# A change to a kernel

A Trainium2 kernel in raw Bass. Each change is traced through the code before it is run; then its result is given, and at the end why.

## The inputs

From the reference program:

~~~python
kernel_name = 'mk_seq_postln_d1_jaxref_r8_1cb8d7'
~~~

The reference program's inputs, by name, type and shape:

~~~text
L0_attn_hidden_states: float32 [4, 256, 256]
L0_attn_ln_w: float32 [256]
L0_attn_ln_b: float32 [256]
L0_attn_W_in: float32 [256, 1288]
L0_attn_dt_bias: float32 [8]
L0_attn_A_log: float32 [8]
L0_attn_D: float32 [8]
L0_attn_norm_w: float32 [512]
L0_attn_W_out: float32 [512, 256]
L0_attn_fc1_w: float32 [256, 1024]
L0_attn_fc1_b: float32 [1024]
L0_attn_fc2_w: float32 [1024, 256]
L0_attn_fc2_b: float32 [256]
L0_ffn_w_fc: float32 [640, 256]
L0_ffn_w_proj: float32 [256, 640]
~~~

## The kernel

This version passes the check below. Parts that the changes do not touch are left out, as marked.

~~~python
import concourse.bass as bass
from concourse import mybir
from contextlib import ExitStack
P = 128
D = 256
KD = D // P
T = 1024
NT = T // P
SEQS = 4
SL = T // SEQS
HALF = T // 2
TPH = HALF // P
NH = 8
HD = 64
GROUPS = 2
REP = NH // GROUPS
DI = NH * HD
KI = DI // P
F1 = 1024
KF = F1 // P
H2 = 640
KH = H2 // P
HP = (KH + 1) // 2
XD = GROUPS * HD + NH
WX = XD + GROUPS * HD
EPS = 1e-5
RING = 6
FSLOTS = 3
PAIRS = REP
ESLOTS = 4
BLK = SL + P
def tensor_order():
    def pair(s, i):
        return [("G", s, i, 0), ("G", s, i, 1)]
    def sums_of_decays(s):
        return [("CB", s, i) for i in range(PAIRS)]
    def ternary_up(s):
        return [("FF1", s, m) for m in range(HP)]
    def ternary_down(s):
        return [("FF2", s)]
    order = [("T", 0, 0), ("T", 0, 1)]
    for h in range(2):
        s0, s1 = 2 * h, 2 * h + 1
        if h == 0:
            order += [("XD", h, 0), ("XD", h, 1)]
        order += [("XT", h)] + [("AM",)] * (h == 0) + [("BT", h)]
        order += [("C", h, i) for i in range(PAIRS)] + [("Z", h, i) for i in range(PAIRS)]
        order += [("FC1", h, 0), ("FC1", h, 1), ("CUMS", h), ("CUMT", h), ("FC1", h, 2), ("FC1", h, 3)]
        order += sums_of_decays(s0) + pair(s0, 0) + [("FC1", h, 4)] + pair(s0, 1) + [("FC1", h, 5), ("SCAN", s0, 0)]
        order += pair(s0, 2) + [("FC1", h, 6), ("SCAN", s0, 1)] + pair(s0, 3) + [("FC1", h, 7), ("SCAN", s0, 2)]
        order += sums_of_decays(s1) + [("SCAN", s0, 3)] + pair(s1, 0) + [("DOWN", s0, 0)] + pair(s1, 1)
        order += [("OUT", s0, 0), ("SS", s0), ("SCAN", s1, 0), ("DOWN", s0, 1), ("OUT", s0, 1)]
        if h == 0:
            order += [("T", 1, 0), ("T", 1, 1)] + pair(s1, 2) + [("SCAN", s1, 1)] + pair(s1, 3)
            order += [("SCAN", s1, 2), ("XD", 1, 0), ("XD", 1, 1), ("SCAN", s1, 3)]
            order += [("DOWN", s1, 0), ("DOWN", s1, 1), ("OUT", s1, 0), ("SS", s1), ("OUT", s1, 1)]
        else:
            order += [("X1T", 0)] + pair(s1, 2) + [("SCAN", s1, 1)] + ternary_up(0) + pair(s1, 3)
            order += [("X1T", 1), ("SCAN", s1, 2)] + ternary_down(0) + ternary_up(1) + [("SCAN", s1, 3)]
            order += [("X1T", 2)] + ternary_down(1) + [("DOWN", s1, 0), ("DOWN", s1, 1)]
            order += [("OUT", s1, 0), ("SS", s1), ("OUT", s1, 1)]
    order += ternary_up(2) + ternary_down(2) + [("X1T", 3)] + ternary_up(3) + ternary_down(3)
    return order
def psum_plan():
    alloc, filled = [], []
    for step in tensor_order():
        kind = step[0]
        if kind == "DOWN":
            alloc.append(("FW",) + step[1:])
        elif kind == "OUT":
            filled.append(("FW",) + step[1:])
        elif kind == "FF2":
            alloc += [step + (0,), step + (1,)]
            filled += [step + (0,), step + (1,)]
        elif kind != "SCAN":
            alloc.append(step)
            filled.append(step)
    return alloc, filled
def block_kernel(nc: bass.Bass, x, w_xdb, w_c, w_z, fc1, fc2, w_out, q_fc, q_proj, cols, rows, b2, out):
    f32, f32r = mybir.dt.float32, mybir.dt.float32r
    ALU = mybir.AluOpType
    ACT = mybir.ActivationFunctionType
    AX = mybir.AxisListType
    alloc, filled = psum_plan()
    BANK = {n: i % RING for i, n in enumerate(alloc)}
    USE = {n: i // RING for i, n in enumerate(alloc)}
    DONE = {n: i + 1 for i, n in enumerate(filled)}
    f_uses = [("T", 0, 0), ("T", 0, 1)] + [("FC1", 0, m) for m in range(KF)] + [("T", 1, 0), ("T", 1, 1)]
    f_uses += [("FC1", 1, m) for m in range(KF)] + [("FF1", s, m) for s in range(SEQS) for m in range(HP)]
    FUSE = {n: i for i, n in enumerate(f_uses)}
    F_SPLITS = [n for n in f_uses if n[0] != "FC1"]
    hi_uses = []
    for h in range(2):
        hi_uses += [("BT", h)] + [("C", h, i) for i in range(PAIRS)] + [("CUMT", h)]
    hi_uses += [("X1T", s) for s in range(SEQS)]
    HI = {n: i + 1 for i, n in enumerate(hi_uses)}
    NORMS = [("first", s) for s in range(SEQS)] + [("second", 0), ("second", 1), ("second", 2), ("third", 0),
                                                   ("third", 1), ("second", 3), ("third", 2), ("third", 3)]
    with ExitStack() as ctx:
        def sb(name, shape, dt=f32):
            return ctx.enter_context(nc.sbuf_tensor(name, shape, dt))
        def sem(name):
            return ctx.enter_context(nc.semaphore(name))
        with nc.sbuf_tensor("q_raw", [P, 2, KD * H2], f32) as q_raw:
            pass
        decay = sb("decay", [P, ESLOTS, 2, BLK])
        with nc.sbuf_tensor("q_below", [P, KD * H2], f32) as q_below:
            pass
        yt_hi, yt_lo = sb("yt_hi", [P, KI, SL], f32r), sb("yt_lo", [P, KI, SL], f32r)
        with nc.sbuf_tensor("stage", [P, 3, F1], f32) as stage:
            pass
        sq = sb("sq", [P, PAIRS, SL])
        xdt = sb("xdt", [P, 2, DI])
        yb = sb("yb", [P, PAIRS, SL])
        with (nc.sbuf_tensor("wx_hi", [P, KD, WX], f32r) as wx_hi, nc.sbuf_tensor("wx_lo", [P, KD, WX], f32r) as wx_lo,
              nc.sbuf_tensor("wc_hi", [P, KD, DI], f32r) as wc_hi, nc.sbuf_tensor("wc_lo", [P, KD, DI], f32r) as wc_lo,
              nc.sbuf_tensor("wz_hi", [P, KD, DI], f32r) as wz_hi, nc.sbuf_tensor("wz_lo", [P, KD, DI], f32r) as wz_lo):
            pass
        h_hi, h_lo = sb("h_hi", [P, 2, KH, SL], f32r), sb("h_lo", [P, 2, KH, SL], f32r)
        sb("w_in_end", [P, 2 * KD * (WX + 2 * DI) - 4 * KH * SL])
        xn = sb("xn", [P, 2, 2, D])
        xs = sb("xs", [P, NT, D])
        feat_hi = sb("feat_hi", [P, KD, HALF], f32r)
        feat_lo = sb("feat_lo", [P, KD, HALF], f32r)
        ftmp = sb("ftmp", [P, FSLOTS, HALF])
        f1_hi, f1_lo = sb("f1_hi", [P, KD, F1], f32r), sb("f1_lo", [P, KD, F1], f32r)
        f2_hi, f2_lo = sb("f2_hi", [P, KF, D], f32r), sb("f2_lo", [P, KF, D], f32r)
        wo_hi, wo_lo = sb("wo_hi", [P, KI, D], f32r), sb("wo_lo", [P, KI, D], f32r)
        q1, q2 = sb("q1", [P, KD, H2], f32r), sb("q2", [P, KH, D], f32r)
        b_hh = sb("b_hh", [P, GROUPS, HALF], f32r)
        b_ll = sb("b_ll", [P, GROUPS, HALF], f32r)
        c_hl = sb("c_hl", [P, GROUPS, PAIRS, HALF], f32r)
        with nc.sbuf_tensor("b2_row", [1, D], f32) as b2_row:
            pass
        xt = sb("xt", [P, HALF])
# ... lines 136 to 163 left out
        banks = [ctx.enter_context(nc.psum_tensor(f"bank{i}", [P, 512], f32)) for i in range(RING)]
        ybank = [ctx.enter_context(nc.psum_tensor(f"ybank{i}", [P, DI], f32)) for i in range(2)]
# ... lines 166 to 183 left out
        x1_ready = sem("x1_ready")
        psum_filled = sem("psum_filled")
        bank_read = [sem(f"bank_read{i}") for i in range(RING)]
        hi_taken = sem("hi_taken")
# ... lines 188 to 211 left out
        def wait_filled(eng, *name):
            eng.wait_ge(psum_filled, DONE[name])
        def wait_split(engine, *name):
            if name[0] == "FC1":
                engine.wait_ge(g_split, name[1] * KF + name[2] + 1)
            else:
                engine.wait_ge(f_split, F_SPLITS.index(name) + 1)
        def wait_read(eng, *name):
            eng.wait_ge(bank_read[BANK[name]], USE[name] + 1)
        def bank(*name):
            return banks[BANK[name]]
        def done_with(*name):
            return bank_read[BANK[name]]
# ... lines 225 to 240 left out
        def staged(u):
            _, k, n = pieces[u]
            return stage[:, u % 3, 0:k * n].rearrange("p (k n) -> p k n", k=k)
        @block.sync
        def _(sp):
            def load_x(s):
                sp.dma_start(xs[:, 2 * s:2 * s + 2, :], x_t[:, 2 * s:2 * s + 2, :]).then_inc(x_in[s], 16)
            def load_w(u):
                sp.dma_start(staged(u), pieces[u][0]).then_inc(w_in[u], 16)
# ... lines 250 to 254 left out
            sp.dma_start(q_raw[:, 0, :].rearrange("p (k n) -> p k n", k=KD),
                         q_fc.rearrange("(k p) n -> p k n", p=P)).then_inc(q_in, 16)
            sp.dma_start(q_raw[:, 1, :].rearrange("p (k n) -> p k n", k=KH),
                         q_proj.rearrange("(k p) n -> p k n", p=P)).then_inc(q_in, 16)
            sp.wait_ge(w_lo, 1)
# ... lines 260 to 273 left out
            sp.wait_ge(stored, 16 * NT)
        @block.tensor
        def _(pe):
            def take(*name):
                if USE[name] > 0:
                    pe.wait_ge(bank_read[BANK[name]], USE[name])
                return banks[BANK[name]]
            def product(dst, lhs, rhs, n, start=True):
                steps = [(a, c, k) for k in range(n) for a, c in ((0, 0), (0, 1), (1, 0))]
                for i, (a, c, k) in enumerate(steps):
                    last = nc.tensor.matmul(dst, lhs(k)[a], rhs(k)[c], start=start and i == 0,
                                            stop=i == len(steps) - 1)
                return last
            def feat(k, c0=0, n=HALF):
                return feat_hi[:, k, c0:c0 + n], feat_lo[:, k, c0:c0 + n]
            def transposes(name, src, t0):
                dst = take(*name)
                for j in range(2):
                    for k in range(KD):
                        last = nc.tensor.transpose(dst[:, k * SL + j * P:k * SL + (j + 1) * P],
                                                   src[:, t0 + j, k * P:(k + 1) * P], ident[:])
                last.then_inc(psum_filled, 1)
            def x_transposes(h, b):
                if h == 0 and b == 0:
                    pe.wait_ge(consts, 1)
                pe.wait_ge(xn_ready, 2 * h + b + 1)
                transposes(("T", h, b), xn[:, b, :, :], 0)
            def token_major_x(h, b):
                wait_split(pe, "T", h, b)
                if h == 0 and b == 0:
                    pe.wait_ge(w_hi, 1)
                    pe.wait_ge(w_lo, 1)
                dst = take("XD", h, b)
                for j in range(2):
                    last = product(dst[:, j * XD:(j + 1) * XD], lambda k, c=(2 * b + j) * P: feat(k, c, P),
                                   lambda k: (wx_hi[:, k, 0:XD], wx_lo[:, k, 0:XD]), KD)
                last.then_inc(psum_filled, 1)
            def feature_major(name, hi, lo, c):
                product(take(*name)[:], lambda k: (hi[:, k, c:c + P], lo[:, k, c:c + P]), feat,
                        KD).then_inc(psum_filled, 1)
            def c_features(h, i):
                if h == 0 and i == 0:
                    pe.wait_ge(w_hi, 2)
                    pe.wait_ge(w_lo, 2)
                feature_major(("C", h, i), wc_hi, wc_lo, i * P)
            def z_features(h, i):
                if h == 0 and i == 0:
                    pe.wait_ge(w_hi, 3)
                    pe.wait_ge(w_lo, 3)
                feature_major(("Z", h, i), wz_hi, wz_lo, i * P)
            def mlp_up(h, m):
                if h == 0 and m == 0:
                    pe.wait_ge(w_hi, 5)
                    pe.wait_ge(w_lo_pool, 2)
                feature_major(("FC1", h, m), f1_hi, f1_lo, m * P)
            def weight_means():
                pe.wait_ge(absum_ready, 2)
                nc.tensor.matmul(take("AM")[:, 0:2], tri1[:, 1, :], absum[:], start=True, stop=True)\
                    .then_inc(psum_filled, 1)
            def sums_by_token(h):
                pe.wait_ge(dt_ready, h + 1)
                tri, one, da = tri1[:, 0, :], tri1[:, 1, :], dtw[:, 7, :, :]
                dst = take("CUMS", h)
                for b in range(2):
                    c = 2 * b * NH
                    nc.tensor.matmul(dst[:, c:c + NH], tri, da[:, 2 * b, :], start=True, stop=True)
                    nc.tensor.matmul(dst[:, c + NH:c + 2 * NH], one, da[:, 2 * b, :], start=True, stop=False)
                    last = nc.tensor.matmul(dst[:, c + NH:c + 2 * NH], tri, da[:, 2 * b + 1, :],
                                            start=False, stop=True)
                last.then_inc(psum_filled, 1)
            def sums_by_head(h):
                da = dtw[:, 7, :, :]
                dst = take("CUMT", h)
                for b in range(2):
                    c = b * SL
                    nc.tensor.matmul(dst[0:NH, c:c + SL], da[:, 2 * b, :], tri1[:].rearrange("p a c -> p (a c)"),
                                     start=True, stop=False)
                    last = nc.tensor.matmul(dst[0:NH, c + P:c + SL], da[:, 2 * b + 1, :], tri1[:, 0, :],
                                            start=False, stop=True)
                last.then_inc(psum_filled, 1)
            def decay_sums(s, i):
                if s % 2 == 0 and i == 0:
                    wait_read(pe, "CUMT", s // 2)
                    if s == 0:
                        pe.wait_ge(sel_ready, 1)
                c0 = (s % 2) * SL
                dst = take("CB", s, i)
                for a in range(2):
                    last = nc.tensor.matmul(dst[:, a * SL:(a + 1) * SL], sel[:, a * REP + i, :],
                                            cumt[:, c0:c0 + SL], start=True, stop=True)
                last.then_inc(psum_filled, 1)
            def scores(s, i, a):
                c0 = (s % 2) * SL
                dst = take("G", s, i, a)
                for key in range(2):
                    keys = slice(c0 + key * P, c0 + (key + 1) * P)
                    queries = slice(c0 + key * P, c0 + SL)
                    place = slice(0, SL) if key == 0 else slice(SL, BLK)
                    nc.tensor.matmul(dst[:, place], b_hh[:, a, keys], c_hl[:, a, i, queries], start=True, stop=False)
                    last = nc.tensor.matmul(dst[:, place], b_ll[:, a, keys], c_hl[:, a, i, queries],
                                            start=False, stop=True)
                last.then_inc(psum_filled, 1)
            def scan(s, i):
                n = s * PAIRS + i
                pe.wait_ge(masked, n + 1)
                if i == 0:
                    pe.wait_ge(xdt_ready, s + 1)
                if i % 2 == 0 and s > 0:
                    pe.wait_ge(y_read, 2 * s + i // 2 - 1)
                for a in range(2):
                    e = decay[:, n % ESLOTS, a, :]
                    head = slice((a * REP + i) * HD, (a * REP + i + 1) * HD)
                    dst = ybank[i // 2][a * HD:(a + 1) * HD, (i % 2) * SL:(i % 2 + 1) * SL]
                    nc.tensor.matmul(dst, xdt[:, 0, head], e[:, 0:SL], start=True, stop=False)
                    last = nc.tensor.matmul(dst[:, P:SL], xdt[:, 1, head], e[:, SL:BLK], start=False, stop=True)
                last.then_inc(y_summed, 1)
            def mlp_down(s, j):
                if s == 0 and j == 0:
                    pe.wait_ge(w_hi, 7)
                    pe.wait_ge(w_lo_pool, 4)
                    pe.wait_ge(b2_ready, 3)
                if j == 0 and s % 2 == 0:
                    wait_split(pe, "FC1", s // 2, KF - 1)
                c = ((s % 2) * 2 + j) * P
                dst = take("FW", s, j)[:, 0:D]
                nc.tensor.matmul(dst, ones_r[:], b2_hl[:], start=True, stop=False)
                product(dst, lambda k: (g_hi[:, k, c:c + P], g_lo[:, k, c:c + P]),
                        lambda k: (f2_hi[:, k, :], f2_lo[:, k, :]), KF, start=False)
            def out_projection(s, j):
                if s == 0 and j == 0:
                    pe.wait_ge(w_hi, 8)
                    pe.wait_ge(w_lo, 4)
                if j == 0:
                    pe.wait_ge(yt_ready, 2 * s + 2)
                product(bank("FW", s, j)[:, D:2 * D],
                        lambda k: (yt_hi[:, k, j * P:(j + 1) * P], yt_lo[:, k, j * P:(j + 1) * P]),
                        lambda k: (wo_hi[:, k, :], wo_lo[:, k, :]), KI).then_inc(psum_filled, 1)
            def square_sums(s):
                pe.wait_ge(sqs_ready, 2 * s + 2)
                dst = take("SS", s)
                for j in range(2):
                    for k in range(2):
                        last = nc.tensor.matmul(dst[:, 2 * j:2 * j + 2], sq[:, 2 * k, j * P:(j + 1) * P], tri1[:, 1, 0:2],
                                                start=k == 0, stop=k == 1)
                last.then_inc(psum_filled, 1)
            def x1_transposes(s):
                pe.wait_ge(x1_ready, s + 1)
                transposes(("X1T", s), xs, 2 * s)
            def ternary_up(s, m2):
                if m2 == 0:
                    wait_read(pe, "X1T", s)
                    if s == 0:
                        pe.wait_ge(q_ready, 2)
                dst = take("FF1", s, m2)
                c = (s % 2) * SL
                for m in range(2 * m2, min(2 * m2 + 2, KH)):
                    for n in range(2 * KD):
                        last = nc.tensor.matmul(dst[:, (m % 2) * SL:(m % 2 + 1) * SL], q1[:, n // 2, m * P:(m + 1) * P],
                                                feat(n // 2, c, SL)[n % 2], start=n == 0, stop=n == 2 * KD - 1)
                last.then_inc(psum_filled, 1)
            def ternary_down(s):
                dst = [take("FF2", s, j) for j in range(2)]
                for m in range(KH):
                    if m % 2 == 0:
                        wait_split(pe, "FF1", s, m // 2)
                    for j in range(2):
                        for n, h in enumerate((h_hi, h_lo)):
                            last = nc.tensor.matmul(dst[j][:, 0:D], h[:, s % 2, m, j * P:(j + 1) * P], q2[:, m, :],
                                                    start=m == 0 and n == 0, stop=m == KH - 1 and n == 1)
                        if m == KH - 1:
                            last.then_inc(psum_filled, 1)
            stages = {
                "T": x_transposes, "XD": token_major_x, "C": c_features, "Z": z_features, "FC1": mlp_up,
                "XT": lambda h: feature_major(("XT", h), wx_hi, wx_lo, 0),
                "BT": lambda h: feature_major(("BT", h), wx_hi, wx_lo, XD),
                "AM": weight_means, "CUMS": sums_by_token, "CUMT": sums_by_head, "CB": decay_sums,
                "G": scores, "SCAN": scan,
                "DOWN": mlp_down, "OUT": out_projection, "SS": square_sums, "X1T": x1_transposes,
                "FF1": ternary_up, "FF2": ternary_down,
            }
            for step in tensor_order():
                stages[step[0]](*step[1:])
        @block.scalar
        def _(act):
            def weight_hi(u):
                act.wait_ge(w_in[u], 16)
                if u == 7:
                    for k in range(KI):
                        last = nc.scalar.activation(piece_hi[u][:, k, :], staged(u)[:, k, :], ACT.Copy,
                                                    scale=colv[:, NW + k:NW + k + 1])
                else:
                    last = nc.scalar.activation(piece_hi[u], staged(u), ACT.Copy)
                last.then_inc(w_hi, 1)
            def f_slot(*name):
                n = FUSE[name]
                if n >= FSLOTS:
                    wait_split(act, *f_uses[n - FSLOTS])
                return ftmp[:, n % FSLOTS, :]
            def features(h, b):
                wait_filled(act, "T", h, b)
                f = f_slot("T", h, b)
                src = bank("T", h, b)
                for k in range(KD):
                    last = nc.scalar.activation(f[:, k * SL:(k + 1) * SL], src[:, k * SL:(k + 1) * SL], ACT.Identity,
                                                scale=colv[:, LNW + k:LNW + k + 1], bias=colv[:, LNB + k:LNB + k + 1])
                last.then_inc(done_with("T", h, b), 1)
            def token_major_x(h, b):
                wait_filled(act, "XD", h, b)
                nc.scalar.activation(xd[:, 2 * b:2 * b + 2, :],
                                     bank("XD", h, b)[:, 0:2 * XD].rearrange("p (t n) -> p t n", t=2),
                                     ACT.Copy).then_inc(done_with("XD", h, b), 1)
            def x_features(h):
                if h == 0:
                    act.wait_ge(b2_ready, 3)
                wait_filled(act, "XT", h)
                nc.scalar.activation(xt[:], bank("XT", h)[:], ACT.Copy).then_inc(done_with("XT", h), 1)
            def b_features(h):
                wait_filled(act, "BT", h)
                for g in range(GROUPS):
                    for half in range(2):
                        last = nc.scalar.activation(b_hh[half * HD:(half + 1) * HD, g, :],
                                                    bank("BT", h)[g * HD:(g + 1) * HD, :], ACT.Copy)
                last.then_inc(hi_taken, 1)
            def c_features(h, i):
                wait_filled(act, "C", h, i)
                for g in range(GROUPS):
                    last = nc.scalar.activation(c_hl[0:HD, g, i, :], bank("C", h, i)[g * HD:(g + 1) * HD, :], ACT.Copy)
                last.then_inc(hi_taken, 1)
            def step_exponentials(h):
                act.wait_ge(u_abs, h + 1)
                nc.scalar.activation(dtw[:, 2, :, :], dtw[:, 1, :, :], ACT.Exp, scale=-1.0).then_inc(u_exp, 1)
            def gates(h, i):
                wait_filled(act, "Z", h, i)
                nc.scalar.activation(zs[:, i, :], bank("Z", h, i)[:], ACT.Silu).then_inc(done_with("Z", h, i), 1)
            def gelu(h, m):
                wait_filled(act, "FC1", h, m)
                nc.scalar.activation(f_slot("FC1", h, m), bank("FC1", h, m)[:], ACT.Gelu_apprx_tanh,
                                     bias=colv[:, FB1 + m:FB1 + m + 1]).then_inc(done_with("FC1", h, m), 1)
            def sums_out(h):
                wait_filled(act, "CUMS", h)
                nc.scalar.activation(cums[:], bank("CUMS", h)[:, 0:TPH * NH].rearrange("p (t n) -> p t n", t=TPH),
                                     ACT.Copy).then_inc(done_with("CUMS", h), 1)
                wait_filled(act, "CUMT", h)
                nc.scalar.activation(cumt[0:NH, :], bank("CUMT", h)[0:NH, :], ACT.Copy).then_inc(hi_taken, 1)
            def decays(s, i):
                n = s * PAIRS + i
                t0 = (s % 2) * 2
                if n == 0:
                    act.wait_ge(q_ready, 2)
                if s % 2 == 0 and i == 0:
                    wait_read(act, "CUMS", s // 2)
                if n >= ESLOTS:
# ... lines 526 to 536 left out
            def squares(s, k):
                act.wait_ge(yg_ready, 2 * s + k + 1)
                if s > 0:
                    wait_filled(act, "SS", s - 1)
                nc.scalar.activation(sq[:, 2 * k:2 * k + 2, :], yb[:, 2 * k:2 * k + 2, :], ACT.Square)\
                    .then_inc(sq_ready, 1)
            def mean_squares(s):
                wait_filled(act, "SS", s)
                nc.scalar.activation(mse[:, s, :], bank("SS", s)[:, 0:4:2], ACT.Copy, scale=1.0 / DI, bias=EPS)\
                    .then_inc(done_with("SS", s), 1)
            def x1_features(s):
                wait_filled(act, "X1T", s)
                c = (s % 2) * SL
                nc.scalar.activation(feat_hi[:, :, c:c + SL], bank("X1T", s)[:].rearrange("p (k t) -> p k t", k=KD),
                                     ACT.Copy).then_inc(hi_taken, 1)
            def squared_relus(s):
                for m2 in range(HP):
                    name = ("FF1", s, m2)
                    wait_filled(act, *name)
                    w = SL * min(2, KH - 2 * m2)
                    f = f_slot(*name)[:, 0:w]
                    nc.scalar.activation(f, bank(*name)[:, 0:w], ACT.Relu).then_inc(done_with(*name), 1)
                    wait_read(act, *name)
                    nc.scalar.activation(f, f, ACT.Square).then_inc(h_ready, 1)
# ... lines 561 to 576 left out
            for h in range(2):
                s0, s1 = 2 * h, 2 * h + 1
                if h == 0:
                    token_major_x(0, 0)
# ... lines 581 to 611 left out
                for i in range(PAIRS):
                    decays(s1, i)
                    if i == 2:
                        squares(s0, 1)
# ... lines 616 to 624 left out
                else:
                    x1_features(0)
                    squared_relus(0)
                    x1_features(1)
                    squares(3, 0)
                    squared_relus(1)
                    squares(3, 1)
                    x1_features(2)
                    mean_squares(3)
                    squared_relus(2)
            x1_features(3)
            squared_relus(3)
        @block.vector
        def _(dve):
            steps = [0]
            def mark(ins):
                ins.then_inc(dve_step, 1)
                steps[0] += 1
                return steps[0]
            def link(ins):
                dve.wait_ge(dve_step, mark(ins))
            def statistics(tiles):
                marks = [mark(nc.vector.bn_stats(st[:, t, :], xs[:, t, :])) for t in tiles]
                for t, m in zip(tiles, marks):
                    dve.wait_ge(dve_step, m)
                    last = nc.vector.bn_aggr(mv[:, t, :], st[:, t, :])
                last.then_inc(var_ready, 1)
            def normalise(t, dst):
                return nc.vector.tensor_scalar(dst, xs[:, t, :], mv[:, t, 0:1], rstd[:, t:t + 1],
                                               ALU.subtract, ALU.mult)
            def first_norm_statistics(s):
                dve.wait_ge(x_in[s], 16)
                statistics((2 * s, 2 * s + 1))
            def first_norm(s):
                dve.wait_ge(rstd_ready, s + 1)
                if s >= 2:
                    wait_filled(dve, "T", 0, s - 2)
                for j in range(2):
                    last = normalise(2 * s + j, xn[:, s % 2, j, :])
                last.then_inc(xn_ready, 1)
            def weight_lo(u):
                dve.wait_ge(w_hi, u + 1)
                if u == 7:
                    for k in range(KI):
                        last = nc.vector.scalar_tensor_tensor(piece_lo[u][:, k, :], staged(u)[:, k, :],
                                                              colv[:, NW + k:NW + k + 1],
                                                              piece_hi[u][:, k, :].bitcast(f32), ALU.mult,
                                                              ALU.subtract)
                else:
                    last = nc.vector.tensor_tensor(piece_lo[u], staged(u), piece_hi[u].bitcast(f32), ALU.subtract)
                last.then_inc(w_lo, 1)
            def split_f(hi, lo, f):
                link(nc.vector.tensor_copy(hi, f))
                nc.vector.tensor_tensor(lo, f, hi.bitcast(f32), ALU.subtract).then_inc(f_split, 1)
            def f_of(*name):
                return ftmp[:, FUSE[name] % FSLOTS, :]
            def features(h, b):
                wait_read(dve, "T", h, b)
                c = slice(b * SL, (b + 1) * SL)
                split_f(feat_hi[:, :, c], feat_lo[:, :, c],
                        f_of("T", h, b).rearrange("p (k t) -> p k t", k=KD))
            def step_inputs(h):
                for b in range(2):
                    wait_read(dve, "XD", h, b)
                if h == 0:
                    dve.wait_ge(vec_in, 32)
                link(nc.vector.tensor_tensor(dtw[:, 0, :, :], xd[:, :, XD - NH:XD],
                                             rowv[:, 0:NH].unsqueeze(1).broadcast_to([P, TPH, NH]), ALU.add))
                nc.vector.scalar_tensor_tensor(dtw[:, 1, :, :], dtw[:, 0, :, :], -1.0, dtw[:, 0, :, :], ALU.mult,
                                               ALU.max).then_inc(u_abs, 1)
            def step_sizes(h):
                dve.wait_ge(u_exp, h + 1)
                u, e, r, s, s2, q, dt, da = (dtw[:, n, :, :] for n in (0, 2, 3, 4, 5, 3, 6, 7))
                link(nc.vector.tensor_scalar(r, e, 2.0, None, ALU.add))
                link(nc.vector.reciprocal(s2, r))
                link(nc.vector.tensor_tensor(s, e, s2, ALU.mult))
                link(nc.vector.tensor_tensor(s2, s, s, ALU.mult))
                link(nc.vector.tensor_scalar(q, s2, 1.0 / 17, None, ALU.mult))
                for n in (15, 13, 11, 9, 7, 5, 3):
                    link(nc.vector.scalar_tensor_tensor(q, q, 1.0 / n, s2, ALU.add, ALU.mult))
                link(nc.vector.scalar_tensor_tensor(q, q, 1.0, s, ALU.add, ALU.mult))
                link(nc.vector.tensor_scalar(s, u, 0.0, None, ALU.max))
                link(nc.vector.scalar_tensor_tensor(dt, q, 2.0, s, ALU.mult, ALU.add))
                if h == 0:
                    dve.wait_ge(expa_ready, 1)
                nc.vector.tensor_tensor(da, dt, expa[:].unsqueeze(1).broadcast_to([P, TPH, NH]), ALU.mult)\
                    .then_inc(dt_ready, 1)
            def b_features(h):
                dve.wait_ge(hi_taken, HI[("BT", h)])
                for g in range(GROUPS):
                    for half in range(2):
                        r = slice(half * HD, (half + 1) * HD)
                        last = nc.vector.tensor_tensor(b_ll[r, g, :], bank("BT", h)[g * HD:(g + 1) * HD, :],
                                                       b_hh[r, g, :].bitcast(f32), ALU.subtract)
                last.then_inc(done_with("BT", h), 1)
            def c_features(h, i):
                dve.wait_ge(hi_taken, HI[("C", h, i)])
                for g in range(GROUPS):
                    last = nc.vector.tensor_tensor(c_hl[HD:P, g, i, :], bank("C", h, i)[g * HD:(g + 1) * HD, :],
                                                   c_hl[0:HD, g, i, :].bitcast(f32), ALU.subtract)
                last.then_inc(done_with("C", h, i), 1)
            def ternary_means():
                wait_filled(dve, "AM")
                link(nc.vector.tensor_scalar(am[:], bank("AM")[:, 0:2], 1.0 / (D * H2), 1e-5, ALU.mult, ALU.max))
                nc.vector.tensor_tensor(am11[:], am[:, 0:1], am[:, 0:1], ALU.mult).then_inc(done_with("AM"), 1)
                mark(nc.vector.tensor_scalar(thr[:, 0, :], am[:], 0.7, None, ALU.mult))
                link(nc.vector.tensor_scalar(thr[:, 1, :], am[:], -0.7, None, ALU.mult))
                mark(nc.vector.tensor_tensor(qscale[:], am11[:], am[:, 1:2], ALU.mult))
            def ternary_weights(n):
                if n > 0:
                    dve.wait_ge(q_ready, n)
                link(nc.vector.tensor_scalar(q_below[:], q_raw[:, n, :], thr[:, 1, n:n + 1], None, ALU.is_lt))
                nc.vector.scalar_tensor_tensor((q1, q2)[n][:].rearrange("p k n -> p (k n)"), q_raw[:, n, :],
                                               thr[:, 0, n:n + 1], q_below[:], ALU.is_gt, ALU.subtract)\
                    .then_inc(q_ready, 1)
            def gelu_parts(h, m):
                wait_read(dve, "FC1", h, m)
                nc.vector.tensor_copy(g_hi[:, m, :], f_of("FC1", h, m)).then_inc(g_copied, 1)
            def sums_out(h):
                dve.wait_ge(hi_taken, HI[("CUMT", h)])
                nc.vector.tensor_tensor(cumt[32:32 + NH, :], bank("CUMT", h)[0:NH, :], cumt[0:NH, :].bitcast(f32),
                                        ALU.subtract).then_inc(done_with("CUMT", h), 1)
            def weighted_scores(s, i):
                n = s * PAIRS + i
                wait_read(dve, "CB", s, i)
                for a in range(2):
                    wait_filled(dve, "G", s, i, a)
                    e = decay[:, n % ESLOTS, a, :]
                    nc.vector.tensor_tensor(e, bank("G", s, i, a)[:, 0:BLK], e, ALU.mult)\
                        .then_inc(done_with("G", s, i, a), 1)
            def gated(s, k):
                tokens = slice((s % 2) * SL, (s % 2 + 1) * SL)
                pairs = slice(2 * k, 2 * k + 2)
                dve.wait_ge(y_summed, s * PAIRS + 2 * k + 2)
                if s > 0:
                    dve.wait_ge(sq_ready, 2 * s + k - 1)
                for i in (2 * k, 2 * k + 1):
                    last = nc.vector.scalar_tensor_tensor(yb[:, i, :], xt[:, tokens], colv[:, DV + i:DV + i + 1],
                                                          ybank[k][:, (i % 2) * SL:(i % 2 + 1) * SL],
                                                          ALU.mult, ALU.add)
                last.then_inc(y_read, 1)
                dve.wait_ge(y_read, 2 * s + k + 1)
                nc.vector.tensor_tensor(yb[:, pairs, :], yb[:, pairs, :], zs[:, pairs, tokens], ALU.mult)\
                    .then_inc(yg_ready, 1)
                dve.wait_ge(yg_ready, 2 * s + k + 1)
                if s > 0:
                    wait_filled(dve, "FW", s - 1, 1)
                nc.vector.tensor_copy(yt_hi[:, pairs, :], yb[:, pairs, :]).then_inc(yt_copied, 1)
                dve.wait_ge(yt_copied, 2 * s + k + 1)
                nc.vector.tensor_tensor(yt_lo[:, pairs, :], yb[:, pairs, :], yt_hi[:, pairs, :].bitcast(f32),
                                        ALU.subtract).then_inc(yt_ready, 1)
            def joined(s):
                dve.wait_ge(rsy_ready, s + 1)
                marks = []
                for j in range(2):
                    t = 2 * s + j
                    wait_filled(dve, "FW", s, j)
                    marks.append(mark(nc.vector.scalar_tensor_tensor(xs[:, t, :], xs[:, t, :], 2.0,
                                                                     bank("FW", s, j)[:, 0:D], ALU.mult, ALU.add)))
                for j in range(2):
                    t = 2 * s + j
                    dve.wait_ge(dve_step, marks[j])
                    nc.vector.scalar_tensor_tensor(xs[:, t, :], bank("FW", s, j)[:, D:2 * D], rsy[:, t:t + 1],
                                                   xs[:, t, :], ALU.mult, ALU.add).then_inc(done_with("FW", s, j), 1)
            def second_norm_statistics(s):
                for j in range(2):
                    wait_read(dve, "FW", s, j)
                statistics((2 * s, 2 * s + 1))
            def second_norm(s):
                dve.wait_ge(rstd_ready, NORMS.index(("second", s)) + 1)
                for j in range(2):
                    last = normalise(2 * s + j, xs[:, 2 * s + j, :])
                last.then_inc(x1_ready, 1)
            def x1_features(s):
                dve.wait_ge(hi_taken, HI[("X1T", s)])
                c = (s % 2) * SL
                nc.vector.tensor_tensor(feat_lo[:, :, c:c + SL], bank("X1T", s)[:].rearrange("p (k t) -> p k t", k=KD),
                                        feat_hi[:, :, c:c + SL].bitcast(f32), ALU.subtract)\
                    .then_inc(done_with("X1T", s), 1)
            def squared_parts(s):
                if s >= 2:
                    wait_filled(dve, "FF2", s - 2, 1)
                for m2 in range(HP):
                    dve.wait_ge(h_ready, s * HP + m2 + 1)
                    m = slice(2 * m2, min(2 * m2 + 2, KH))
                    w = SL * (m.stop - m.start)
                    split_f(h_hi[:, s % 2, m, :], h_lo[:, s % 2, m, :],
                            f_of("FF1", s, m2)[:, 0:w].rearrange("p (k t) -> p k t", t=SL))
            def output_sums(s):
                for j in range(2):
                    t = 2 * s + j
                    wait_filled(dve, "FF2", s, j)
                    if j == 0:
                        dve.wait_ge(x1_ready, s + 1)
                    nc.vector.scalar_tensor_tensor(xs[:, t, :], bank("FF2", s, j)[:, 0:D], qscale[:],
                                                   xs[:, t, :], ALU.mult, ALU.add)\
                        .then_inc(done_with("FF2", s, j), 1)
                for j in range(2):
                    wait_read(dve, "FF2", s, j)
                statistics((2 * s, 2 * s + 1))
            def outputs(s):
                dve.wait_ge(rstd_ready, NORMS.index(("third", s)) + 1)
                for t in (2 * s, 2 * s + 1):
                    normalise(t, xs[:, t, :]).then_inc(out_ready, 1)
            first_norm_statistics(0)
            first_norm(0)
            weight_lo(0)
            first_norm_statistics(1)
            first_norm(1)
            features(0, 0)
            weight_lo(1)
            features(0, 1)
            dve.wait_ge(consts, 1)
            nc.vector.tensor_copy(sel[:], sel_f[:].unsqueeze(2).broadcast_to([40, NH, P])).then_inc(sel_ready, 1)
            dve.wait_ge(b2_in, 16)
            nc.vector.tensor_copy(ones_r[:], tri1[0:64, 1, :]).then_inc(b2_ready, 1)
            nc.vector.tensor_copy(b2_hl[0:1, :], b2_row[:]).then_inc(b2_ready, 1)
            dve.wait_ge(b2_ready, 2)
            nc.vector.tensor_tensor(b2_hl[32:33, :], b2_row[:], b2_hl[0:1, :].bitcast(f32), ALU.subtract)\
                .then_inc(b2_ready, 1)
            for h in range(2):
                s0, s1 = 2 * h, 2 * h + 1
                if h == 0:
                    first_norm_statistics(2)
                    first_norm_statistics(3)
                    first_norm(2)
                    first_norm(3)
                    weight_lo(2)
                    step_inputs(0)
                    ternary_means()
                    ternary_weights(0)
                    ternary_weights(1)
                b_features(h)
                for i in range(PAIRS):
                    c_features(h, i)
                step_sizes(h)
                gelu_parts(h, 0)
                gelu_parts(h, 1)
                sums_out(h)
                gelu_parts(h, 2)
                gelu_parts(h, 3)
                if h == 0:
                    weight_lo(7)
                weighted_scores(s0, 0)
                weighted_scores(s0, 1)
                weighted_scores(s0, 2)
                gelu_parts(h, 4)
                weighted_scores(s0, 3)
                gelu_parts(h, 5)
                gated(s0, 0)
                gelu_parts(h, 6)
                gelu_parts(h, 7)
                gated(s0, 1)
                weighted_scores(s1, 0)
                weighted_scores(s1, 1)
                joined(s0)
                weighted_scores(s1, 2)
                second_norm_statistics(s0)
                if h == 0:
                    features(1, 0)
                    weighted_scores(1, 3)
                    features(1, 1)
                    second_norm(0)
                    gated(1, 0)
                    gated(1, 1)
                    step_inputs(1)
                    joined(1)
                    second_norm_statistics(1)
                    second_norm(1)
                else:
                    x1_features(0)
                    squared_parts(0)
                    weighted_scores(3, 3)
                    second_norm(2)
                    x1_features(1)
                    gated(3, 0)
                    output_sums(0)
                    outputs(0)
                    squared_parts(1)
                    gated(3, 1)
                    x1_features(2)
                    output_sums(1)
                    outputs(1)
                    joined(3)
            second_norm_statistics(3)
            squared_parts(2)
            second_norm(3)
            x1_features(3)
            output_sums(2)
            outputs(2)
            squared_parts(3)
            output_sums(3)
            outputs(3)
        @block.gpsimd
        def _(pool):
            def rstd_of(kind, s):
                n = NORMS.index((kind, s))
                pool.wait_ge(var_ready, n + 1)
                nc.gpsimd.tensor_scalar(vare[:, n, :], mv[:, 2 * s:2 * s + 2, 1], EPS, None, ALU.add)\
                    .then_inc(eps_added, 1)
                pool.wait_ge(eps_added, n + 1)
                nc.gpsimd.tensor_tensor(rstd[:, 2 * s:2 * s + 2], vare[:, n, :], mhalf[:], ALU.pow)\
                    .then_inc(rstd_ready, 1)
            def weight_lo(u):
                pool.wait_ge(w_hi, u + 1)
                nc.gpsimd.tensor_tensor(piece_lo[u], staged(u), piece_hi[u].bitcast(f32), ALU.subtract)\
                    .then_inc(w_lo_pool, 1)
            def gelu_lo(h, m):
                pool.wait_ge(g_copied, h * KF + m + 1)
                nc.gpsimd.tensor_tensor(g_lo[:, m, :], ftmp[:, FUSE[("FC1", h, m)] % FSLOTS, :],
                                        g_hi[:, m, :].bitcast(f32), ALU.subtract).then_inc(g_split, 1)
            def stepped_x(s):
                if s == 0:
                    pool.wait_ge(w_lo, 4)
                if s % 2 == 0:
                    pool.wait_ge(dt_ready, s // 2 + 1)
                if s > 0:
                    pool.wait_ge(y_summed, s * PAIRS)
                for j in range(2):
                    t = (s % 2) * 2 + j
                    x_heads = xd[:, t, 0:GROUPS * HD].rearrange("p (g d) -> p g d", g=GROUPS)\
                        .unsqueeze(2).broadcast_to([P, GROUPS, REP, HD])
                    dt_heads = dtw[:, 6, t, :].rearrange("p (g r) -> p g r", g=GROUPS)\
                        .unsqueeze(3).broadcast_to([P, GROUPS, REP, HD])
                    last = nc.gpsimd.tensor_tensor(xdt[:, j, :].rearrange("p (g r d) -> p g r d", g=GROUPS, r=REP),
                                                   x_heads, dt_heads, ALU.mult)
                last.then_inc(xdt_ready, 1)
            def mask(s, i):
                n = s * PAIRS + i
                for a in range(2):
                    wait_read(pool, "G", s, i, a)
                    e = decay[:, n % ESLOTS, a, :].rearrange("p (k t) -> p k t", t=P)[:, 0:3:2, :]
                    last = nc.gpsimd.affine_select(out=e, in_=e, compare_op=ALU.is_ge, fill=0.0, base=0,
                                                   pattern=[[0, 2], [1, P]], channel_multiplier=-1)
                last.then_inc(masked, 1)
            def squares(s, k):
                pool.wait_ge(sq_ready, 2 * s + k + 1)
                nc.gpsimd.tensor_tensor(sq[:, 2 * k, :], sq[:, 2 * k, :], sq[:, 2 * k + 1, :], ALU.add)\
                    .then_inc(sqs_ready, 1)
            def mixer_scale(s):
                wait_read(pool, "SS", s)
                nc.gpsimd.tensor_tensor(rsy[:, 2 * s:2 * s + 2], mse[:, s, :], mhalf[:], ALU.pow).then_inc(rsy_ready, 1)
            nc.gpsimd.memset(mhalf[:], -0.5)
            nc.gpsimd.memset(ident[:], 0.0).then_inc(zeroed, 1)
            nc.gpsimd.memset(tri1[:], 1.0).then_inc(zeroed, 1)
            nc.gpsimd.memset(sel_f[:], 0.0).then_inc(zeroed, 1)
            nc.gpsimd.memset(cumt[:].bitcast(f32), 0.0).then_inc(zeroed, 1)
            nc.gpsimd.memset(b2_hl[:].bitcast(f32), 0.0).then_inc(zeroed, 1)
            pool.wait_ge(zeroed, 5)
            nc.gpsimd.affine_select(out=ident[:], in_=ident[:], compare_op=ALU.not_equal, fill=1.0, base=0,
                                    pattern=[[-1, P]], channel_multiplier=1)
            nc.gpsimd.affine_select(out=tri1[:, 0, :], in_=tri1[:, 0, :], compare_op=ALU.is_ge, fill=0.0, base=0,
                                    pattern=[[1, P]], channel_multiplier=-1)
            nc.gpsimd.affine_select(out=sel_f[:], in_=sel_f[:], compare_op=ALU.not_equal, fill=1.0, base=0,
                                    pattern=[[-1, NH]], channel_multiplier=1).then_inc(zeroed, 1)
            pool.wait_ge(zeroed, 6)
            nc.gpsimd.affine_select(out=sel_f[:], in_=sel_f[:], compare_op=ALU.not_equal, fill=1.0, base=-32,
                                    pattern=[[-1, NH]], channel_multiplier=1).then_inc(consts, 1)
            rstd_of("first", 0)
            rstd_of("first", 1)
            rstd_of("first", 2)
            rstd_of("first", 3)
            for u in (3, 4, 5, 6):
                weight_lo(u)
            for h in range(2):
                s0, s1 = 2 * h, 2 * h + 1
                for m in range(2):
                    gelu_lo(h, m)
                stepped_x(s0)
                for m in range(2, 4):
                    gelu_lo(h, m)
                mask(s0, 0)
                mask(s0, 1)
                gelu_lo(h, 4)
                mask(s0, 2)
                gelu_lo(h, 5)
                mask(s0, 3)
                gelu_lo(h, 6)
                gelu_lo(h, 7)
                squares(s0, 0)
                stepped_x(s1)
                mask(s1, 0)
                squares(s0, 1)
                mask(s1, 1)
                mixer_scale(s0)
                mask(s1, 2)
                rstd_of("second", s0)
                mask(s1, 3)
                squares(s1, 0)
                if h == 1:
                    rstd_of("third", 0)
                squares(s1, 1)
                if h == 1:
                    rstd_of("third", 1)
                mixer_scale(s1)
                rstd_of("second", s1)
            rstd_of("third", 2)
            rstd_of("third", 3)
def kernel(**inputs):
    import numpy as np
    import concourse.bacc as bacc
    from concourse.bass_utils import run_bass_kernel_spmd
    a = {n.removeprefix("L0_"): np.asarray(v) for n, v in inputs.items()}
    w = a["attn_W_in"]
    xb0, b0, c0, dt0 = DI, DI + P, DI + 2 * P, 2 * DI + 2 * P
    def paired(m):
        return m.reshape(-1, GROUPS, REP, HD).transpose(0, 2, 1, 3).reshape(-1, DI)
    arrays = {
        "x": a["attn_hidden_states"].reshape(T, D),
        "w_xdb": np.concatenate([w[:, xb0:xb0 + P], w[:, dt0:dt0 + NH], w[:, b0:b0 + P]], axis=1),
        "w_c": paired(w[:, c0:c0 + DI]),
        "w_z": paired(w[:, 0:DI]),
        "fc1": a["attn_fc1_w"],
        "fc2": a["attn_fc2_w"],
        "w_out": paired(a["attn_W_out"].T).T,
        "q_fc": a["ffn_w_fc"].T,
        "q_proj": a["ffn_w_proj"].T,
        "cols": np.concatenate([v.reshape(-1, P).T for v in (
            a["attn_ln_w"], a["attn_ln_b"], a["attn_fc1_b"], paired(a["attn_norm_w"]),
            paired(np.repeat(a["attn_D"], HD)))], axis=1),
        "rows": np.concatenate([a["attn_dt_bias"], a["attn_A_log"]])[None, :],
        "b2": a["attn_fc2_b"][None, :],
    }
    arrays = {n: np.ascontiguousarray(v) for n, v in arrays.items()}
    nc = bacc.Bacc("TRN2", target_bir_lowering=False, num_devices=1)
    args = [nc.dram_tensor(n, v.shape, mybir.dt.from_np(v.dtype), kind="ExternalInput").ap() for n, v in arrays.items()]
    out = nc.dram_tensor("out", (T, D), mybir.dt.float32, kind="ExternalOutput").ap()
    block_kernel(nc, *args, out)
    result = run_bass_kernel_spmd(nc, [arrays], core_ids=[0])
    return result.results[0]["out"].reshape(SEQS, SL, D)
~~~

## The check

Each version is built for the chip and then run in the instruction-level simulator with its race detector on. The run must end, and the outputs must be finite and agree with the reference within bounds. A version can fail by a data race, a semaphore race, a deadlock, NaN or inf, wrong values, a read of memory that it has not written, or a refusal by the build. The simulator fills memory that was never written with NaN and refuses most reads of bytes that still belong to an earlier tile. The race detector takes semaphore waits and drains, with what follows from them, as order. Queue order serves between TensorE's matmuls and transposes, except in the row-tile case below; on another engine it does not order a compute instruction's write after an earlier compute instruction's read, whatever the distance. It also counts as data races, when nothing orders them, two engines on one PSUM bank and 32-partition quadrant, reads included; two matmuls from different row tiles of one tiling mode into one bank and quadrant; and two Pool instructions in which different Q7 cores both read or both write the same 16 partitions, the cores being counted from each operand's start partition. A wait on an engine's compute instruction covers its earlier compute instructions. Most reads of SBUF or PSUM bytes last written under another tensor's name are refused, padding included.

## Change 1, to the kernel above

~~~diff
--- before.py
+++ after.py
@@ -57,8 +57,8 @@
         else:
             order += [("X1T", 0)] + pair(s1, 2) + [("SCAN", s1, 1)] + ternary_up(0) + pair(s1, 3)
             order += [("X1T", 1), ("SCAN", s1, 2)] + ternary_down(0) + ternary_up(1) + [("SCAN", s1, 3)]
-            order += [("X1T", 2)] + ternary_down(1) + [("DOWN", s1, 0), ("DOWN", s1, 1)]
-            order += [("OUT", s1, 0), ("SS", s1), ("OUT", s1, 1)]
+            order += [("DOWN", s1, 0), ("DOWN", s1, 1), ("X1T", 2), ("OUT", s1, 0), ("SS", s1), ("OUT", s1, 1)]
+            order += ternary_down(1)
     order += ternary_up(2) + ternary_down(2) + [("X1T", 3)] + ternary_up(3) + ternary_down(3)
     return order
 def psum_plan():
@@ -95,7 +95,7 @@
     hi_uses += [("X1T", s) for s in range(SEQS)]
     HI = {n: i + 1 for i, n in enumerate(hi_uses)}
     NORMS = [("first", s) for s in range(SEQS)] + [("second", 0), ("second", 1), ("second", 2), ("third", 0),
-                                                   ("third", 1), ("second", 3), ("third", 2), ("third", 3)]
+                                                   ("second", 3), ("third", 1), ("third", 2), ("third", 3)]
     with ExitStack() as ctx:
         def sb(name, shape, dt=f32):
             return ctx.enter_context(nc.sbuf_tensor(name, shape, dt))
@@ -432,16 +432,15 @@
                                                 feat(n // 2, c, SL)[n % 2], start=n == 0, stop=n == 2 * KD - 1)
                 last.then_inc(psum_filled, 1)
             def ternary_down(s):
-                dst = [take("FF2", s, j) for j in range(2)]
-                for m in range(KH):
-                    if m % 2 == 0:
-                        wait_split(pe, "FF1", s, m // 2)
-                    for j in range(2):
+                for j in range(2):
+                    dst = take("FF2", s, j)
+                    for m in range(KH):
+                        if j == 0 and m % 2 == 0:
+                            wait_split(pe, "FF1", s, m // 2)
                         for n, h in enumerate((h_hi, h_lo)):
-                            last = nc.tensor.matmul(dst[j][:, 0:D], h[:, s % 2, m, j * P:(j + 1) * P], q2[:, m, :],
+                            last = nc.tensor.matmul(dst[:, 0:D], h[:, s % 2, m, j * P:(j + 1) * P], q2[:, m, :],
                                                     start=m == 0 and n == 0, stop=m == KH - 1 and n == 1)
-                        if m == KH - 1:
-                            last.then_inc(psum_filled, 1)
+                    last.then_inc(psum_filled, 1)
             stages = {
                 "T": x_transposes, "XD": token_major_x, "C": c_features, "Z": z_features, "FC1": mlp_up,
                 "XT": lambda h: feature_major(("XT", h), wx_hi, wx_lo, 0),
@@ -845,22 +844,24 @@
             for h in range(2):
                 s0, s1 = 2 * h, 2 * h + 1
                 if h == 0:
-                    first_norm_statistics(2)
-                    first_norm_statistics(3)
-                    first_norm(2)
-                    first_norm(3)
                     weight_lo(2)
                     step_inputs(0)
                     ternary_means()
                     ternary_weights(0)
-                    ternary_weights(1)
                 b_features(h)
                 for i in range(PAIRS):
                     c_features(h, i)
                 step_sizes(h)
                 gelu_parts(h, 0)
                 gelu_parts(h, 1)
+                if h == 0:
+                    ternary_weights(1)
                 sums_out(h)
+                if h == 0:
+                    first_norm_statistics(2)
+                    first_norm_statistics(3)
+                    first_norm(2)
+                    first_norm(3)
                 gelu_parts(h, 2)
                 gelu_parts(h, 3)
                 if h == 0:
@@ -899,15 +900,15 @@
                     x1_features(1)
                     gated(3, 0)
                     output_sums(0)
-                    outputs(0)
-                    squared_parts(1)
                     gated(3, 1)
                     x1_features(2)
-                    output_sums(1)
-                    outputs(1)
+                    squared_parts(1)
+                    outputs(0)
                     joined(3)
             second_norm_statistics(3)
+            output_sums(1)
             squared_parts(2)
+            outputs(1)
             second_norm(3)
             x1_features(3)
             output_sums(2)
@@ -982,14 +983,15 @@
                                     pattern=[[-1, NH]], channel_multiplier=1).then_inc(consts, 1)
             rstd_of("first", 0)
             rstd_of("first", 1)
-            rstd_of("first", 2)
-            rstd_of("first", 3)
             for u in (3, 4, 5, 6):
                 weight_lo(u)
             for h in range(2):
                 s0, s1 = 2 * h, 2 * h + 1
                 for m in range(2):
                     gelu_lo(h, m)
+                if h == 0:
+                    rstd_of("first", 2)
+                    rstd_of("first", 3)
                 stepped_x(s0)
                 for m in range(2, 4):
                     gelu_lo(h, m)
@@ -1014,10 +1016,9 @@
                 if h == 1:
                     rstd_of("third", 0)
                 squares(s1, 1)
-                if h == 1:
-                    rstd_of("third", 1)
                 mixer_scale(s1)
                 rstd_of("second", s1)
+            rstd_of("third", 1)
             rstd_of("third", 2)
             rstd_of("third", 3)
 def kernel(**inputs):
~~~

### Trace

1. Hunks in order.
   - Tail of `tensor_order`, h=1: DOWN(3,0), DOWN(3,1) go before X1T2, and FF2(1) goes after OUT(3,1). This renumbers BANK, USE and DONE.
   - `NORMS`: ("second",3) goes before ("third",1).
   - PE `ternary_down`: j becomes the outer loop, and each `take` comes just before its own bank is filled.
   - DVE, h=0: statistics and norms 2 and 3 come after `sums_out`; `ternary_weights(1)` comes after `gelu_parts(0,1)`.
   - DVE tail: `output_sums(1)` and `outputs(1)` come later, and `squared_parts(1)`, `outputs(0)` are regrouped.
   - Pool: rstd first 2 and 3 come after `gelu_lo(0,1)`; rstd third 1 comes after second 3.

2. Norm counters. DVE `statistics` calls now run first 0-3, second 0, 1, 2, third 0 (`output_sums(0)`), second 3, third 1, third 2, third 3. `NORMS` gives second 3 index 8 and third 1 index 9. Pool calls `rstd_of` in that same order: third 0 before squares(3,1), second 3 after `mixer_scale(3)`, then third 1. `outputs(0)` waits rstd_ready 8, `second_norm(3)` waits 9 and `outputs(1)` waits 10. All three match.

3. Could the moved first norms deadlock Pool and DVE? Pool waits var_ready 3 after gelu_lo(0,0) and (0,1), which need g_copied 1 and 2. DVE does both gelu_parts before `first_norm_statistics(2)`. Between them stands DVE `sums_out(0)`, which waits `hi_taken` for CUMT. PE needs dt_ready 1 for that, given by `step_sizes(0)`, and CUMT (alloc 18, bank 0) needs Z1 read by ACT. ACT's gelus 3 and 4 need g_split 1 and 2, which Pool gives before its new wait. Gelu 5 needs g_split 3, from gelu_lo(0,2), which comes after g_copied 3 and therefore after DVE `sums_out` in the old order as well. No cycle follows from the printed lines.

4. Next, `stepped_x(0)` waits w_lo 4, met by `weight_lo(7)` on DVE. DVE gets there after `first_norm(3)`, which needs rstd_ready 4, and Pool gives that just before `stepped_x(0)`. The x loads cannot hang on weight_lo(2), because statistics 2 and 3 formerly ran before it. Part of SP's program is left out.

5. xn slots: `first_norm(2)` overwrites xn[:,0] that T(0,0) read, and `wait_filled(dve, "T", 0, 0)` orders it. T(1,0) comes much later and waits xn_ready 3.

6. q_raw shares bytes with decay. `ternary_weights(1)` now reads q_raw as late as after gelu_parts(0,1). Can ACT write decay first? `if n == 0: act.wait_ge(q_ready, 2)` stands ahead of the first decays. q_below shares yt_hi/yt_lo; `gated(0,0)` writes those only after y_summed 2, which follows masked and decays and so q_ready 2. thr is ordered by the `link` on its second write, whose wait covers the first. q_below's second write waits q_ready 1. `ternary_up` waits q_ready 2 for q2 and q1.

7. Banks in the tail. Number the allocations from X1T0=0: G320=1, G321=2, FF1(0)=3,4,5, G330=6, G331=7, X1T1=8, FF2(0)=9,10, FF1(1)=11,12,13, FW30=14, FW31=15, X1T2=16, SS3=17, FF2(1)=18,19, FF1(2)=20,21,22, FF2(2)=23,24, X1T3=25, FF1(3)=26,27,28, FF2(3)=29,30. Each take needs the entry six earlier to be read:
   - FW30 needs X1T1 read (DVE x1_features(1)); FW31 and X1T2 need FF2(0,0) and FF2(0,1) (`output_sums(0)`).
   - SS3 and FF2(1) need FF1(1,0..2) (ACT Relu).
   - FF1(2) needs FW30, FW31 (`joined(3)`) and X1T2 (DVE).
   - FF2(2) needs SS3 (ACT) and FF2(1,0) (`output_sums(1)`). X1T3 needs FF2(1,1).
   - FF2(3) needs FF2(2) (`output_sums(2)`).

8. psum_filled order. `filled` has FF1(1), X1T2, FW30, SS3, FW31, FF2(1,0), FF2(1,1). PE increments at X1T2, OUT30, SS3, OUT31, then after j=0 and j=1. DOWN adds none on either side. The two agree.

9. Run DVE against the others. `gated(3,0)` needs SCAN(3,1), which is ahead of FF1(0). `output_sums(0)` needs FF2(0), whose splits come from `squared_parts(0)`. `gated(3,1)` needs SCAN(3,3); ahead of it FF1(1) needs X1T1 read and G330, G331 read, all done earlier on DVE. DVE `x1_features(2)` then needs ACT x1_features(2). ACT passes squares(3,0), squared_relus(1) with slots freed by `squared_parts(0)`, and squares(3,1), whose yg_ready 8 is `gated(3,1)`. PE's X1T2 needs x1_ready 3 and FF2(0,1) read, both done.

10. `squared_parts(1)` now comes after x1_features(2). Does PE need it before X1T2? FF2(1), which waits those splits, now comes after OUT(3,1), so no. h_ready 4 to 6 are available. `joined(3)` needs rsy_ready 4: Pool squares(3,1) gives sqs_ready 8, PE does SS3, ACT reads it, and Pool scales. Pool's earlier wait for third 0 was met by `output_sums(0)`.

11. After `joined(3)`: second statistics 3, then `output_sums(1)`, whose FF2(1) has splits and banks. `squared_parts(2)` needs FF1(2) filled (FW banks read) and ftmp slots freed by `squared_parts(1)`. `outputs(1)` and `second_norm(3)` get rstd_ready 10 and 9. X1T3 follows FF2(2), which needs splits of FF1(2) and `output_sums(1)`, both earlier. The last round closes the same way, with `output_sums(2)` ahead of `squared_parts(3)`.

12. Overwrites. feat columns 0:256 are rewritten by x1_features(2) after X1T2 is filled, and FF1(0) is earlier on PE; columns 256:512 likewise after FF1(1). h slot 0 is rewritten by `squared_parts(2)` after FF2(0,1) is filled, which with j outermost is still the last reader; slot 1 waits FF2(1,1). xs tiles 2 and 3 and their mv and st are rewritten in `output_sums(1)` under x1_ready 2 and FF2 filled. `outputs(1)` waits rstd_ready, which follows the statistics.

13. PSUM use. With j outer, DVE may read FF2(s,0) while PE fills FF2(s,1), in different banks. A start matmul clears has_written over its bank and the quadrants written, as the Trainium skill states in PSUM; FF2 groups hold one bank each, and OUT starts in an FW bank only after the DOWN group there has ended. yt is reused only under FW(2,1) filled.

14. No fault was found. The riskiest new access is DVE's late read of q_raw against ACT's decay writes, closed by `act.wait_ge(q_ready, 2)`. The riskiest ordering is FF1(2) taking FW banks, closed by `joined(3)` standing before `squared_parts(2)`. The forecast is a pass, with some doubt left for the unprinted SP and ACT lines.

Verdict before the run: it passes the check (chance of passing: 90 in 100).

### Result

The version passed the check.

## Why change 1 passed

A near version deadlocked:

~~~text
DeadlockException: Deadlock detected!
simulate(): machine quiescent with 61 timeline(s) still parked — deadlock:
  core 0 I-1124: parked on SemWait { wait: SyncWait { sync_type: semaphore, id: 133, ant_name: Some("bank_read3"), wait_mode: sem_ge_imm, wait_value: Some(19), wait_reg: None }, receive_overhead_ns: 29 }
  core 0 I-1141: parked on Devi
~~~

From that version to this one:

~~~diff
--- before.py
+++ after.py
@@ -900,8 +900,8 @@
                     x1_features(1)
                     gated(3, 0)
+                    output_sums(0)
                     gated(3, 1)
                     x1_features(2)
                     squared_parts(1)
-                    output_sums(0)
                     outputs(0)
                     joined(3)
~~~

Change 1 puts DOWN(3,0) and DOWN(3,1) before X1T(2). The DVE therefore has to empty the older banks before it waits for X1T(2).

The ring has six banks. Counted from 0, FW(3,1) is allocation 117, so its bank is 3 and its USE is 19. Six earlier stands FF2(0,0), allocation 111. `take` makes PE wait for `bank_read3` to reach 19. The 19th increment is the `done_with("FF2", s, j)` in `output_sums(0)`.

X1T(2) comes after FW(3,1) on PE and is copied by ACT. Only then can DVE `x1_features(2)` pass its `hi_taken` wait. This version calls `output_sums(0)` after `gated(3, 0)`, ahead of `x1_features(2)`, so PE gets its bank. FF2(0) itself needs nothing from the DVE later than `squared_parts(0)`, which stands earlier.

The near version differs only in calling `output_sums(0)` after `x1_features(2)` and `squared_parts(1)`. That closes a cycle: PE waits for FF2(0,0) to be read, ACT for X1T(2) to be filled, and DVE for ACT. The printed wait, `bank_read3` at 19, is exactly the `take` of FW(3,1). The rule comes from the code: `take` waits for the read of the bank's previous use, and each engine's program waits in order.

The trace in hindsight. The forecast was right. Steps 7 and 9 decided it. Step 7 gives "FW31 and X1T2 need FF2(0,0) and FF2(0,1) (`output_sums(0)`)", and step 9 has both reads done before the DVE waits for X1T(2). Step 14 names a different ordering, FF1(2) on the FW banks, as the riskiest; the near run shows that `output_sums(0)` against `x1_features(2)` was the tight one.

Step 4 rests partly on unprinted SP lines, and the ACT order between the printed parts was not visible either. The pass settles both doubts for the simulator. A run on a chip is not run.

To carry over. When steps are reordered over a ring of PSUM banks, find for each moved `take` the read that frees its bank, and check that this read stands on its engine before any wait for work that PE does after that `take`.
